# Recommendation tower: embedding gather, pairwise products, two relu layers, top MLP

A Trainium2 kernel in raw Bass, and a series of changes to it. Each change is traced through the code, then its result is given.

The kernel walks 32 groups of four 128-column tiles; groups 0, 1 and the last three are unrolled and the rest run in a loop that steps through three slots. Indirect DMAs gather table rows into `gat`, the sync queue writes them to a DRAM scratch tensor and reads shifted copies back into `first` and `second`, and GpSimd multiplies these into the five chunks of `z`; for group 0 the tensor engine picks the rows and the vector engine multiplies them. The scalar engine rounds `z` into `z_hi`, GpSimd forms the remainder `z_lo`, and the tensor engine accumulates `layer0` into `ps_c` and `layer1` into a ring of six PSUM banks. Scalar and vector engines scale these banks into three `prod` buffers, GpSimd folds them, and the vector engine reduces them into `csum` and then `c1`. Orders between engines come from counting semaphores; in the group bodies most targets are the group number times the increments per group, plus an offset.

## The inputs

The reference program's inputs, by name, type and shape:

~~~text
dense_ctx: float32 [512, 16]
ids: int32 [512, 32]
tbl_0: float32 [1250, 32]
tbl_1: float32 [125000, 32]
tbl_2: float32 [125000, 32]
tbl_3: float32 [125000, 32]
tbl_4: float32 [12500, 32]
tbl_5: float32 [12500, 32]
tbl_6: float32 [1250, 32]
tbl_7: float32 [1250, 32]
tbl_8: float32 [125000, 32]
tbl_9: float32 [12500, 32]
tbl_10: float32 [12500, 32]
tbl_11: float32 [125000, 32]
tbl_12: float32 [12500, 32]
tbl_13: float32 [1000, 32]
tbl_14: float32 [125000, 32]
tbl_15: float32 [1000, 32]
tbl_16: float32 [12500, 32]
tbl_17: float32 [125000, 32]
tbl_18: float32 [1000, 32]
tbl_19: float32 [12500, 32]
tbl_20: float32 [1000, 32]
tbl_21: float32 [1000, 32]
tbl_22: float32 [1000, 32]
tbl_23: float32 [1000, 32]
tbl_24: float32 [1250, 32]
tbl_25: float32 [1000, 32]
tbl_26: float32 [1250, 32]
tbl_27: float32 [1000, 32]
tbl_28: float32 [1000, 32]
tbl_29: float32 [1000, 32]
tbl_30: float32 [1250, 32]
tbl_31: float32 [1250, 32]
W_top1: float32 [272, 512]
b_top1: float32 [512]
W_top2: float32 [512, 256]
b_top2: float32 [256]
W_top3: float32 [256, 1]
L0_rec_filter_0: float32 [1, 1024, 128]
L0_rec_filter_1: float32 [1, 4096, 128]
~~~

## The kernel

This version passes the check below.

~~~python
from contextlib import ExitStack
import numpy as np
import concourse.bass as bass
from concourse import mybir
F32 = mybir.dt.float32
F32R = mybir.dt.float32r
I32 = mybir.dt.int32
U32 = mybir.dt.uint32
ALU = mybir.AluOpType
ACT = mybir.ActivationFunctionType
AX = mybir.AxisListType
B, F, D, N, DENSE = 512, 32, 32, 128, 16
TOP1, TOP2 = 512, 256
STACK = 64 + DENSE + 1
TOP_LOADS = 6
P = 128
BT = P // D
GB = 16
DT = P // GB
TILES = B // BT
TG = 4
GROUPS = TILES // TG
COLS = TG * P
KP = 5
SH = P // F
BANK = 512
HB = BANK // N
NK = F // HB
RING = 6
SLOTS = 3
BUFS = 3
LASTK = KP - 1
WHOLE = 1
SPLIT = KP - WHOLE
WARM_UP = 10
FIRST_ROWS = SLOTS * TG
PICKS = {"first": 0, 0: 1, 1: 2, 2: 3, 3: 4, 4: 5}
PICK_ORDER = (4, 0, 1, 2, 3)
W1_LOADS = 4
ACT_BANKS = ((0, 1, 3, 5, 6),) * TG
DVE_BANKS = tuple(tuple(k for k in range(NK) if k not in a) for a in ACT_BANKS)
FOLD = 6
HALVES = 2
def signals(banks, g, u, k):
    if k < 0:
        g, u, k = (g, u - 1, k + NK) if u else (g.plus(-1), TG - 1, k + NK)
    return g.times(sum(map(len, banks)), sum(map(len, banks[:u])) + sum(x <= k for x in banks[u]))
class Group:
    def __init__(self, i, r):
        self.i, self.r = (i if 0 <= r < SLOTS else i + r // SLOTS), r % SLOTS
    def plus(self, n):
        return Group(self.i, self.r + n)
    def times(self, k, add=0):
        return self.i * (SLOTS * k) + (self.r * k + add)
    def uses(self, k):
        return self.i * k + k
def wait(engine, semaphore, value):
    if not isinstance(value, int) or value > 0:
        engine.wait_ge(semaphore, value)
def over_groups(engine, body):
    body(Group(0, 0), 0)
    body(Group(0, 1), 1)
    loops = (GROUPS - 2) // SLOTS - 1
    with engine.Fori(0, loops) as i:
        for r in range(2, 2 + SLOTS):
            body(Group(i, r), None)
    for g in range(2 + SLOTS * loops, GROUPS):
        body(Group(g // SLOTS, g % SLOTS), g)
LAST = Group((GROUPS - 1) // SLOTS, (GROUPS - 1) % SLOTS)
def tower(nc, ids, bounds, copy_of, ones_of_b, picks, table, dense_x, dense_w, w0a, w0b, w1, wt1, wt2, bt2, wt3, y):
    ctx = ExitStack()
    with ctx:
        def sb(name, shape, dt=F32):
            return ctx.enter_context(nc.sbuf_tensor(name, shape, dt))
        def sem(name):
            return ctx.enter_context(nc.semaphore(name))
        et = nc.dram_tensor("et_scratch", [2 * F, B * D], F32, kind="Internal").ap()
        ids_sb = sb("ids_sb", [P, TILES], I32)
        idf = sb("idf", [P, TILES])
        neg = sb("neg", [P, TILES])
        bounds_sb = sb("bounds_sb", [P, 3])
        rows = sb("rows", [P, TILES + TG], U32)
        rows_now = sb("rows_now", [P, SLOTS, TG], U32)
        gat = sb("gat", [P, SLOTS, TG * D])
        es = sb("es", [P, SLOTS, TG, F])
        first = sb("first", [P, COLS])
        second = sb("second", [P, KP, COLS])
        z = sb("z", [P, KP, COLS])
        z_hi = sb("z_hi", [P, KP, COLS], F32R)
        z_lo = sb("z_lo", [P, KP, COLS], F32R)
        copy_sb = sb("copy_sb", [P, 2])
        picks_sb = sb("picks_sb", [P, BT, 2, P + P // 2])
        c_both = sb("c_both", [P, SLOTS, 2 * COLS], F32R)
        w0_sum = sb("w0_sum", [P, KP, N])
        w0_hi = sb("w0_hi", [P, KP, N], F32R)
        w0_lo = sb("w0_lo", [P, KP, N], F32R)
        w1_hi = sb("w1_hi", [P, F, N], F32R)
        w1_lo = sb("w1_lo", [P, F, N], F32R)
        prod = sb("prod", [P, BUFS, F // 2, N, 2])
        csum = sb("csum", [P, SLOTS, N, TG])
        c1_parts = sb("c1_parts", [P, N, TG])
        c1 = sb("c1", [P, SLOTS, N])
        ones_b = sb("ones_b", [P, GB])
        h0 = sb("h0", [P, B])
        dense_x_sb = sb("dense_x_sb", [STACK, B])
        dense_w_sb = sb("dense_w_sb", [STACK, TOP1])
        dense_x_r = sb("dense_x_r", [STACK, B], F32R)
        dense_w_r = sb("dense_w_r", [STACK, TOP1], F32R)
        h0_hi = sb("h0_hi", [P, B], F32R)
        h0_lo = sb("h0_lo", [P, B], F32R)
        h1 = sb("h1", [P, B])
        c1_end = sb("c1_end", [P, TG, N])
        wt1_sb = sb("wt1_sb", [P, 2, TOP1])
        wt1_hi = sb("wt1_hi", [P, 2, TOP1], F32R)
        wt1_lo = sb("wt1_lo", [P, 2, TOP1], F32R)
        wt2_sb = sb("wt2_sb", [P, TOP1 // P, TOP2])
        bt2_sb = sb("bt2_sb", [P, TOP2 // P])
        wt3_sb = sb("wt3_sb", [P, TOP2 // P])
        y_sb = sb("y_sb", [1, B])
        w1_raw, w0_raw = (prod[:, b, :, :, :].rearrange("p a n t -> p (a n t)").rearrange("p (h n) -> p h n", n=N)
                          for b in (2, 1))
        c_hi, c_lo = c_both[:, :, 0:COLS], c_both[:, :, COLS:2 * COLS]
        w0a_sb = w0_raw[:, 0:KP, :]
        w0b_sb = w0_raw[:, KP:2 * KP, :]
        a1_hi, a1_lo = (x[:, 0:TOP1 // P * HB, :].rearrange("p (k h) n -> p k (h n)", h=HB) for x in (w1_hi, w1_lo))
        a2 = second[:, 0:2, :]
        wt2_hi, wt2_lo = (x[:, 0:2, :].rearrange("p a (k n) -> p (a k) n", n=TOP2) for x in (z_hi, z_lo))
        h1_hi, h1_lo = z_hi[:, 3, :], z_lo[:, 3, :]
        ps_y = ctx.enter_context(nc.psum_tensor("ps_y", [P, RING, BANK], F32))
        ps_c = ctx.enter_context(nc.psum_tensor("ps_c", [P, COLS], F32))
        ps_h1 = ctx.enter_context(nc.psum_tensor("ps_h1", [P, B], F32))
        ids_in = sem("ids_in")
        w0_in = sem("w0_in")
        w1_in = [sem(f"w1_in{n}") for n in range(W1_LOADS)]
        top_in = sem("top_in")
        rows_step = sem("rows_step")
        rows_past = sem("rows_past")
        w_ready = sem("w_ready")
        w1_hi_ready = sem("w1_hi_ready")
        w1_lo_ready = sem("w1_lo_ready")
        picks_zeroed = sem("picks_zeroed")
        picks_in = sem("picks_in")
        picked = sem("picked")
        first_copied = sem("first_copied")
        w0_step = sem("w0_step")
        ones_in = sem("ones_in")
        rows_staged = sem("rows_staged")
        pool_passed = sem("pool_passed")
        sp_passed = sem("sp_passed")
        gathered = [sem(f"gathered{s}") for s in range(SLOTS)]
        et_written = sem("et_written")
        pairs_in = [sem(f"pairs_in{k}") for k in range(KP)]
        es_ready = sem("es_ready")
        z_ready = sem("z_ready")
        z_hi_ready = sem("z_hi_ready")
        z_lo_ready = sem("z_lo_ready")
        l0_done = sem("l0_done")
        c_hi_ready = sem("c_hi_ready")
        c_lo_ready = sem("c_lo_ready")
        first_c_hi = sem("first_c_hi")
        first_c_lo = sem("first_c_lo")
        h0_done = sem("h0_done")
        y_ready = sem("y_ready")
        act_scaled = sem("act_scaled")
        dve_scaled = sem("dve_scaled")
        folded = sem("folded")
        reduced = sem("reduced")
        parts_rectified = sem("parts_rectified")
        c1_ready = sem("c1_ready")
        h1_done = sem("h1_done")
        end_rectified = sem("end_rectified")
        h1_hi_ready = sem("h1_hi_ready")
        h1_ready = sem("h1_ready")
        stacked_rest = sem("stacked_rest")
        h1_lo_ready = sem("h1_lo_ready")
        last_h1_lo = sem("last_h1_lo")
        top_hi_ready = sem("top_hi_ready")
        top_lo_ready = sem("top_lo_ready")
        a1_hi_ready = sem("a1_hi_ready")
        a1_lo_ready = sem("a1_lo_ready")
        mm_top = sem("mm_top")
        act_top = sem("act_top")
        y_out = sem("y_out")
        block = ctx.enter_context(nc.Block())
        def buffer_of(g, u):
            return (TG * g.r + u) % BUFS
        def before(g, u, n=1):
            return (g, u - n) if u >= n else (g.plus(-1), u + TG - n)
        def bank_of(g, u, k):
            return (NK * (TG * g.r + u) + k) % RING
        free = [ps_y[:, bank_of(LAST, TG - 1, k), :] for k in range(NK - RING, NK)]
        ps_a1, ps_a2, ps_out = [ps_c[:, :]] + free[:3], free[3:5], free[5]
        early, late = slice(0, GB * (GROUPS - 1)), slice(GB * (GROUPS - 1), B)
        @block.sync
        def _(sp):
            sp.dma_start(ids_sb[:, :], ids).then_inc(ids_in, 16)
            sp.dma_start(bounds_sb[:, :], bounds).then_inc(ids_in, 16)
            def filters(n):
                fields = slice(n * F // W1_LOADS, (n + 1) * F // W1_LOADS)
                sp.dma_start(w1_raw[:, fields, :], w1[:, fields, :]).then_inc(w1_in[n], 16)
            filters(0)
            sp.dma_start(w0a_sb, w0a).then_inc(w0_in, 16)
            sp.dma_start(w0b_sb, w0b).then_inc(w0_in, 16)
            sp.dma_start(copy_sb[:, :], copy_of).then_inc(w0_in, 16)
            sp.wait_ge(picks_zeroed, 1)
            for q in range(BT):
                sp.dma_start(picks_sb[q * F:(q + 1) * F, q, :, :], picks).then_inc(picks_in, 16)
            sp.dma_start(ones_b[:, :], ones_of_b).then_inc(ones_in, 16)
            sp.wait_ge(gathered[0], 16 * TG)
            for n in range(1, W1_LOADS):
                filters(n)
            def stage(g):
                sp.dma_start(rows_now[:, g.r, :], rows[:, bass.ds(g.times(TG), TG)]).then_inc(rows_staged, 16)
            def pairs(g, following=False):
                cols = g.times(COLS)
                sp.wait_ge(gathered[g.r], g.uses(16 * TG))
                sp.sem_inc(sp_passed, 1)
                if following:
                    stage(g.plus(1))
                for copy in range(2):
                    here = et[copy * F:(copy + 1) * F, bass.ds(cols, COLS)].rearrange("f (b c) -> b f c", b=BT)
                    sp.dma_start(here, gat[:, g.r, :]).then_inc(et_written, 16)
                sp.wait_ge(et_written, g.times(32))
                sp.sem_inc(sp_passed, 1)
                wait(sp, z_ready, g.times(KP))
                sp.sem_inc(sp_passed, 1)
                row = B * D
                lead = et[0:1, bass.ds(cols, COLS)]
                def shifted(rows_on, step):
                    return bass.AP(tensor=lead.tensor, offset=lead.offset + rows_on * row,
                                   ap=[[row, F], [step, SH], [1, COLS]])
                sp.dma_start(first[:, :], shifted(0, 0)).then_inc(pairs_in[0], 16)
                for k in range(KP):
                    sp.dma_start(second[:, k, :], shifted(SH * k, row if k < LASTK else 0)).then_inc(pairs_in[k], 16)
            for g in range(1, SLOTS):
                pairs(Group(0, g))
            sp.wait_ge(rows_step, 10)
            sp.wait_ge(rows_past, 1)
            stage(Group(0, SLOTS))
            sp.dma_start(wt1_sb[:, :, :], wt1[0:2 * P, :].rearrange("(k p) n -> p k n", p=P)).then_inc(top_in, 16)
            sp.dma_start(dense_w_sb[:, :], dense_w).then_inc(top_in, 16)
            sp.dma_start(wt2_sb[:, :, :], wt2.rearrange("(k p) n -> p k n", p=P)).then_inc(top_in, 16)
            sp.dma_start(wt3_sb[:, :], wt3).then_inc(top_in, 16)
            sp.dma_start(bt2_sb[:, :], bt2).then_inc(top_in, 16)
            sp.dma_start(dense_x_sb[:, :], dense_x).then_inc(top_in, 16)
            def body(g, number):
                if number is None or number + SLOTS < GROUPS:
                    pairs(g.plus(SLOTS), number is None or number + SLOTS + 1 < GROUPS)
            over_groups(sp, body)
            sp.wait_ge(act_top, 3)
            sp.dma_start(y, y_sb[:, :]).then_inc(y_out, 16)
            sp.wait_ge(y_out, 16)
        @block.gpsimd
        def _(pool):
            def gather(g, tiles):
                if 0 in tiles:
                    pool.wait_ge(es_ready, g.times(1, 1 - SLOTS))
                    wait(pool, et_written, g.times(32, -32 * SLOTS))
                    pool.wait_ge(rows_staged, g.times(16, 16 * (1 - SLOTS)))
                    pool.sem_inc(pool_passed, 1)
                for u in tiles:
                    pool.indirect_dma_start(
                        out=gat[:, g.r, u * D:(u + 1) * D], out_offset=None, in_=table,
                        in_offset=bass.IndirectOffsetOnAxis(ap=rows_now[:, g.r, u:u + 1], axis=0),
                    ).then_inc(gathered[g.r], 16)
            def split_z(g, k):
                pool.wait_ge(z_hi_ready, g.times(SPLIT, k + 1 - WHOLE))
                wait(pool, l0_done, g.times(1))
                nc.gpsimd.tensor_tensor(z_lo[:, k, :], z[:, k, :], z_hi[:, k, :].bitcast(F32),
                                        ALU.subtract).then_inc(z_lo_ready, 1)
            def multiply(g, k):
                pool.wait_ge(pairs_in[k], g.times(32 if k == 0 else 16))
                if k < WHOLE:
                    wait(pool, l0_done, g.times(1))
                else:
                    wait(pool, z_lo_ready, g.times(SPLIT, k + 1 - KP))
                nc.gpsimd.tensor_tensor(z[:, k, :], first[:, :], second[:, k, :], ALU.mult).then_inc(z_ready, 1)
            def fold(g, u):
                last_bank = 2 * FOLD // HB - 1
                pool.wait_ge(act_scaled, signals(ACT_BANKS, g, u, last_bank))
                pool.wait_ge(dve_scaled, signals(DVE_BANKS, g, u, last_bank))
                buf = buffer_of(g, u)
                low, high = prod[:, buf, 0:FOLD // 2, :, :], prod[:, buf, FOLD // 2:FOLD, :, :]
                nc.gpsimd.tensor_tensor(high, high, low, ALU.add).then_inc(folded, 1)
            nc.gpsimd.memset(picks_sb[:, :, :, :], 0.0).then_inc(picks_zeroed, 1)
            pool.wait_ge(rows_step, 5)
            for n in range(FIRST_ROWS):
                pool.indirect_dma_start(
                    out=gat[:, n // TG, n % TG * D:(n % TG + 1) * D], out_offset=None, in_=table,
                    in_offset=bass.IndirectOffsetOnAxis(ap=rows[:, n:n + 1], axis=0),
                ).then_inc(gathered[n // TG], 16)
            Z_AT_FIRST = {0: ((1, 0), (1, 1), (1, 2)), 1: ((1, 3), (1, 4)), 3: ((2, 0),)}
            Z_LO_AT_FIRST = {1: (1,), 2: (2, 3, 4)}
            Z_AT = {0: ((1, 1), (1, 2), (1, 3)), 1: ((1, 4),), 3: ((2, 0),)}
            Z_LO_AT = {1: (1, 2), 2: (3, 4)}
            def body(g, number):
                more = number is None or number + 1 < GROUPS
                for u in range(TG):
                    products = (Z_AT_FIRST if number == 0 else Z_AT).get(u, ())
                    splits = (Z_LO_AT_FIRST if number == 0 else Z_LO_AT).get(u, ()) if more else ()
                    for n in range(max(len(products), len(splits))):
                        if n < len(products) and (number is None or number + products[n][0] < GROUPS):
                            multiply(g.plus(products[n][0]), products[n][1])
                        if n < len(splits):
                            split_z(g.plus(1), splits[n])
                    if u >= 2 and (number is None or number + SLOTS < GROUPS):
                        gather(g.plus(SLOTS), ((0,), (1, 2, 3))[u - 2])
                    fold(g, u)
                    if number == GROUPS - 1 and u < 3:
                        low, whole, high, rounded = remainders[u]
                        pool.wait_ge(top_hi_ready, rounded)
                        nc.gpsimd.tensor_tensor(low, whole, high.bitcast(F32), ALU.subtract).then_inc(top_lo_ready, 1)
            remainders = ((wt1_lo[:, :, :], wt1_sb[:, :, :], wt1_hi[:, :, :], 1), (wt2_lo, wt2_sb[:, :, :], wt2_hi, 4),
                          (h0_lo[:, :], h0[:, :], h0_hi[:, :], 5))
            over_groups(pool, body)
            pool.wait_ge(h1_ready, 1)
            pool.wait_ge(h1_hi_ready, 1)
            nc.gpsimd.tensor_tensor(h1_lo[:, early], h1[:, early], h1_hi[:, early].bitcast(F32),
                                    ALU.subtract).then_inc(h1_lo_ready, 1)
        @block.scalar
        def _(act):
            def split_z(g, k):
                act.wait_ge(z_ready, g.times(KP, k + 1))
                wait(act, l0_done, g.times(1))
                nc.scalar.activation(z_hi[:, k, :], z[:, k, :], ACT.Copy,
                                     scale=copy_sb[:, 0:1] if k == LASTK else 1.0).then_inc(z_hi_ready, 1)
            def rectify_first(tiles, hi_ready):
                act.wait_ge(l0_done, 1)
                cols = slice(tiles.start * P, tiles.stop * P)
                nc.scalar.activation(c_hi[:, 0, cols], ps_c[:, cols], ACT.Relu).then_inc(hi_ready, 1)
            def rectify_hi(g):
                act.wait_ge(l0_done, g.times(1, 1))
                if not isinstance(g.i, int) or g.i > 0:
                    act.wait_ge(h0_done, g.times(1, 1 - SLOTS))
                nc.scalar.activation(c_hi[:, g.r, :], ps_c[:, :], ACT.Relu).then_inc(c_hi_ready, 1)
            def rectify_parts(g):
                act.wait_ge(reduced, g.times(TG * HALVES, TG * HALVES))
                wait(act, c1_ready, g.times(1))
                nc.scalar.activation(c1_parts[:, :, :], csum[:, g.r, :, :], ACT.Relu).then_inc(parts_rectified, 1)
            def round_top(out, whole):
                nc.scalar.activation(out, whole, ACT.Copy).then_inc(top_hi_ready, 1)
            def rectify_end(u):
                act.wait_ge(reduced, LAST.times(TG * HALVES, (u + 1) * HALVES))
                nc.scalar.activation(c1_end[:, u, :], csum[:, LAST.r, :, u], ACT.Relu).then_inc(end_rectified, 1)
            def scale(g, u, k):
                if k == ACT_BANKS[u][0]:
                    if u == 0:
                        act.wait_ge(es_ready, g.times(1, 1))
                    wait(act, reduced, g.times(TG * HALVES, (u + 1 - BUFS) * HALVES))
                act.wait_ge(y_ready, g.times(TG * NK, u * NK + k + 1))
                for j in range(HB):
                    h = HB * k + j
                    last = nc.scalar.activation(prod[:, buffer_of(g, u), h // 2, :, h % 2],
                                                ps_y[:, bank_of(g, u, k), j * N:(j + 1) * N], ACT.Copy,
                                                scale=es[:, g.r, u, h:h + 1])
                last.then_inc(act_scaled, 1)
            def round_w1(banks):
                for k in banks:
                    act.wait_ge(w1_in[k * W1_LOADS // NK], 16)
                    nc.scalar.activation(w1_hi[:, k * HB:(k + 1) * HB, :], w1_raw[:, k * HB:(k + 1) * HB, :],
                                         ACT.Copy).then_inc(w1_hi_ready, 1)
            round_w1((0, 1))
            act.wait_ge(picked, 1)
            nc.scalar.activation(first[:, :], ps_y[:, PICKS["first"], :], ACT.Copy).then_inc(first_copied, 1)
            act.wait_ge(w0_in, 48)
            act.wait_ge(z_ready, 1)
            nc.scalar.activation(z_hi[:, LASTK, :], z[:, LASTK, :], ACT.Copy, scale=copy_sb[:, 0:1]).then_inc(z_hi_ready, SPLIT)
            round_w1((2, 3, 4, 5))
            rectify_first(slice(0, 1), first_c_hi)
            rectify_first(slice(1, TG), c_hi_ready)
            round_w1((6, 7))
            def body(g, number):
                more = number is None or number + 1 < GROUPS
                for u in range(TG):
                    for k in range(NK):
                        if number == 0 and (u, k) == (2, 0):
                            act.wait_ge(w1_lo_ready, NK)
                        if k in ACT_BANKS[u]:
                            scale(g, u, k)
                        for (n, chunk), at in (Z_HI_AT_FIRST if number == 0 else Z_HI_AT).items():
                            if at == (u, k) and (number is None or number + n < GROUPS):
                                split_z(g.plus(n), chunk)
                        if (u, k) == (1, 6) and number != 0:
                            rectify_parts(g.plus(-1))
                        if number == GROUPS - 1 and (u, k) == (0, 4):
                            act.wait_ge(top_in, TOP_LOADS * 16)
                            act.wait_ge(l0_done, GROUPS)
                            round_top(wt1_hi[:, :, :], wt1_sb[:, :, :])
                        if number == GROUPS - 1 and (u, k) == (0, 7):
                            round_top(dense_x_r[:, :], dense_x_sb[:, :])
                        if number == GROUPS - 1 and (u, k) == (1, 2):
                            round_top(dense_w_r[:, :], dense_w_sb[:, :])
                        if number == GROUPS - 1 and (u, k) == (1, 4):
                            round_top(wt2_hi, wt2_sb[:, :, :])
                        if number == GROUPS - 1 and (u, k) == (2, 1):
                            act.wait_ge(h0_done, GROUPS)
                            round_top(h0_hi[:, :], h0[:, :])
                        if number == GROUPS - 1 and (u, k) in ((2, 7), (3, 5)):
                            rectify_end(u - 2)
                        if more and (u, k) == (3, 1):
                            rectify_hi(g.plus(1))
            Z_HI_AT_FIRST = {(1, 1): (0, 5), (1, 2): (0, 7), (1, 3): (1, 1), (1, 4): (1, 5)}
            Z_HI_AT = {(1, 1): (0, 3), (1, 2): (0, 5), (1, 3): (1, 0), (1, 4): (1, 5)}
            over_groups(act, body)
            act.wait_ge(h1_done, GROUPS - 1)
            nc.scalar.activation(h1_hi[:, early], ps_h1[:, early], ACT.Copy).then_inc(h1_hi_ready, 1)
            nc.scalar.activation(h1[:, early], ps_h1[:, early], ACT.Copy).then_inc(h1_ready, 1)
            rectify_end(2)
            rectify_end(3)
            act.wait_ge(h1_done, GROUPS)
            nc.scalar.activation(h1_hi[:, late], ps_h1[:, late], ACT.Copy).then_inc(h1_hi_ready, 1)
            for j in range(TOP1 // P):
                act.wait_ge(mm_top, j + 1)
                nc.scalar.activation(a1_hi[:, j, :], ps_a1[j], ACT.Relu).then_inc(a1_hi_ready, 1)
            for j in range(TOP2 // P):
                act.wait_ge(mm_top, 5 + j)
                nc.scalar.activation(a2[:, j, :], ps_a2[j], ACT.Relu, bias=bt2_sb[:, j:j + 1]).then_inc(act_top, 1)
            act.wait_ge(mm_top, 7)
            nc.scalar.activation(y_sb[:, :], ps_out[0:1, :], ACT.Copy).then_inc(act_top, 1)
        @block.vector
        def _(dve):
            nc.vector.memset(rows[:, TILES:TILES + TG], 0).then_inc(rows_past, 1)
            dve.wait_ge(ids_in, 32)
            for part, at in ((slice(0, FIRST_ROWS), 0), (slice(FIRST_ROWS, TILES), 5)):
                nc.vector.tensor_copy(idf[:, part], ids_sb[:, part]).then_inc(rows_step, 1)
                dve.wait_ge(rows_step, at + 1)
                nc.vector.tensor_scalar(neg[:, part], idf[:, part], 0.0, bounds_sb[:, 1:2], ALU.is_lt,
                                        ALU.mult).then_inc(rows_step, 1)
                dve.wait_ge(rows_step, at + 2)
                nc.vector.tensor_tensor(idf[:, part], idf[:, part], neg[:, part], ALU.add).then_inc(rows_step, 1)
                dve.wait_ge(rows_step, at + 3)
                nc.vector.tensor_scalar(neg[:, part], idf[:, part], 0.0, bounds_sb[:, 0:1], ALU.max,
                                        ALU.min).then_inc(rows_step, 1)
                dve.wait_ge(rows_step, at + 4)
                nc.vector.tensor_scalar(rows[:, part], neg[:, part], bounds_sb[:, 2:3], None, ALU.add).then_inc(rows_step, 1)
            dve.wait_ge(w0_in, 48)
            nc.vector.tensor_tensor(w0_sum[:, :, :], w0a_sb, w0b_sb, ALU.add).then_inc(w0_step, 1)
            dve.wait_ge(w0_step, 1)
            nc.vector.tensor_copy(w0_hi[:, :, :], w0_sum[:, :, :]).then_inc(w0_step, 1)
            dve.wait_ge(w0_step, 2)
            nc.vector.tensor_tensor(w0_lo[:, 0:LASTK, :], w0_sum[:, 0:LASTK, :], w0_hi[:, 0:LASTK, :].bitcast(F32),
                                    ALU.subtract).then_inc(w_ready, 1)
            nc.vector.scalar_tensor_tensor(out=w0_lo[:, LASTK, :], in0=w0_hi[:, LASTK, :].bitcast(F32), scalar=copy_sb[:, 1:2],
                                           in1=w0_sum[:, LASTK, :], op0=ALU.mult, op1=ALU.add).then_inc(w_ready, 1)
            def turn(g):
                dve.wait_ge(gathered[g.r], g.uses(16 * TG))
                nc.vector.transpose(es[:, g.r, :, :], gat[:, g.r, :].rearrange("p (u o d) -> p o u d", u=TG, d=DT)).then_inc(es_ready, 1)
            def multiply_picked(k, place):
                dve.wait_ge(picked, place)
                nc.vector.tensor_tensor(z[:, k, :], first[:, :], ps_y[:, PICKS[k], :], ALU.mult).then_inc(z_ready, 1)
            def rest_first(tiles, lo_ready):
                dve.wait_ge(first_c_hi, 1)
                dve.wait_ge(c_hi_ready, 1)
                cols = slice(tiles.start * P, tiles.stop * P)
                nc.vector.scalar_tensor_tensor(out=c_lo[:, 0, cols], in0=ps_c[:, cols], scalar=0.0,
                                               in1=c_hi[:, 0, cols].bitcast(F32),
                                               op0=ALU.max, op1=ALU.subtract).then_inc(lo_ready, 1)
            def rest_c(g):
                dve.wait_ge(c_hi_ready, g.times(1, 1))
                nc.vector.scalar_tensor_tensor(out=c_lo[:, g.r, :], in0=ps_c[:, :], scalar=0.0, in1=c_hi[:, g.r, :].bitcast(F32),
                                               op0=ALU.max, op1=ALU.subtract).then_inc(c_lo_ready, 1)
            def sum_h0(g):
                dve.wait_ge(c_lo_ready, g.times(1, 1))
                nc.vector.tensor_reduce(
                    h0[:, bass.ds(g.times(GB), GB)],
                    c_both[:, g.r, :].bitcast(F32).rearrange("p (o b d) -> p b o d", b=GB, d=DT),
                    AX.XY, ALU.add).then_inc(h0_done, 1)
            def scale(g, u, k):
                if k == DVE_BANKS[u][0]:
                    if u == 0:
                        dve.wait_ge(es_ready, g.times(1, 1))
                    wait(dve, reduced, g.times(TG * HALVES, (u + 1 - BUFS) * HALVES))
                dve.wait_ge(y_ready, g.times(TG * NK, u * NK + k + 1))
                fields = slice(HB * k, HB * (k + 1))
                pairs = slice(HB // 2 * k, HB // 2 * (k + 1))
                nc.vector.tensor_tensor(
                    prod[:, buffer_of(g, u), pairs, :, :],
                    ps_y[:, bank_of(g, u, k), :].rearrange("p (a n t) -> p a n t", n=N, t=2),
                    es[:, g.r, u, fields].rearrange("p (a t) -> p a t", t=2).unsqueeze(2).to_broadcast([P, HB // 2, N, 2]),
                    ALU.mult).then_inc(dve_scaled, 1)
            def reduce(g, u, half):
                if half == 0:
                    dve.wait_ge(folded, g.times(TG, u + 1))
                    dve.wait_ge(act_scaled, signals(ACT_BANKS, g, u, NK - 1))
                    dve.wait_ge(dve_scaled, signals(DVE_BANKS, g, u, NK - 1))
                maps = slice(half * N // HALVES, (half + 1) * N // HALVES)
                nc.vector.tensor_reduce(csum[:, g.r, maps, u], prod[:, buffer_of(g, u), FOLD // 2:F // 2, maps, :].rearrange("p a n t -> p n a t"),
                                        AX.XY, ALU.add).then_inc(reduced, 1)
            def add_parts(g):
                dve.wait_ge(parts_rectified, g.times(1, 1))
                nc.vector.tensor_reduce(c1[:, g.r, :], c1_parts[:, :, :], AX.X, ALU.add).then_inc(c1_ready, 1)
            def rest_w1(k):
                dve.wait_ge(w1_hi_ready, k + 1)
                part = slice(k * HB, (k + 1) * HB)
                nc.vector.tensor_tensor(w1_lo[:, part, :], w1_raw[:, part, :],
                                        w1_hi[:, part, :].bitcast(F32), ALU.subtract).then_inc(w1_lo_ready, 1)
            rest_w1(0)
            rest_w1(1)
            dve.wait_ge(first_copied, 1)
            for place, k in enumerate(PICK_ORDER):
                multiply_picked(k, place + 2)
                if place in (2, 3):
                    rest_w1(place)
            dve.wait_ge(z_hi_ready, SPLIT)
            nc.vector.tensor_tensor(z_lo[:, LASTK, :], z[:, LASTK, :], z_hi[:, LASTK, :].bitcast(F32),
                                    ALU.subtract).then_inc(z_lo_ready, SPLIT)
            turn(Group(0, 0))
            rest_w1(4)
            rest_w1(5)
            rest_first(slice(0, 1), first_c_lo)
            rest_first(slice(1, TG), c_lo_ready)
            def stack_rest(rounded, whole, at, rows):
                dve.wait_ge(top_hi_ready, at)
                nc.vector.tensor_tensor(rounded[rows, :], whole[rows, :], rounded[rows, :].bitcast(F32),
                                        ALU.subtract).then_inc(stacked_rest, 1)
            def body(g, number):
                more = number is None or number + 1 < GROUPS
                for u in range(TG):
                    for k in range(NK):
                        if number == 0 and u == 0 and k in (0, 3):
                            rest_w1({0: 6, 3: 7}[k])
                        if k in DVE_BANKS[u]:
                            scale(g, u, k)
                        if number == 0 and (u, k) == (1, 2):
                            sum_h0(g)
                        closing = number == GROUPS - 1 and u == 3
                        if k == 2 and closing:
                            reduce(g, 2, 0)
                        elif k == 2 and not (number == 0 and u < 2):
                            reduce(*before(g, u, 2), 1)
                        if (u, k) == (2, 4) and number != 0:
                            add_parts(g.plus(-1))
                        if k == 6 and closing:
                            reduce(g, 2, 1)
                        elif k == 6 and not (number == 0 and u == 0):
                            reduce(*before(g, u), 0)
                        if number == GROUPS - 1 and (u, k) == (2, 7):
                            reduce(g, 1, 1)
                        if number != 0 and (u, k) == (0, 4):
                            sum_h0(g)
                        if number == GROUPS - 1 and (u, k) == (1, 3):
                            stack_rest(dense_x_r, dense_x_sb, 2, slice(32, 32 + DENSE))
                        if number == GROUPS - 1 and (u, k) == (2, 3):
                            stack_rest(dense_w_r, dense_w_sb, 3, slice(64, STACK))
                        if more and (u, k) == (2, 3):
                            turn(g.plus(1))
                        if more and (u, k) == (3, 3):
                            rest_c(g.plus(1))
            over_groups(dve, body)
            for half in range(HALVES):
                reduce(LAST, TG - 1, half)
            dve.wait_ge(h1_hi_ready, 2)
            nc.vector.tensor_tensor(h1_lo[:, late], ps_h1[:, late], h1_hi[:, late].bitcast(F32),
                                    ALU.subtract).then_inc(last_h1_lo, 1)
            for j in range(TOP1 // P):
                dve.wait_ge(a1_hi_ready, j + 1)
                nc.vector.scalar_tensor_tensor(out=a1_lo[:, j, :], in0=ps_a1[j], scalar=0.0, in1=a1_hi[:, j, :].bitcast(F32),
                                               op0=ALU.max, op1=ALU.subtract).then_inc(a1_lo_ready, 1)
        @block.tensor
        def _(pe):
            def layer0(g, k, number=None):
                if k == 0:
                    wait(pe, c_lo_ready, g.times(1))
                if k < WHOLE or (number == 0 and k < LASTK):
                    if number == 0:
                        pe.wait_ge(z_ready, PICK_ORDER.index(k) + 1)
                    else:
                        pe.wait_ge(z_ready, g.times(KP, k + 1))
                    nc.tensor.matmul(ps_c[:, :], w0_sum[:, k, :], z[:, k, :].rearrange("p (b o d) -> p o b d", b=GB, d=DT),
                                     start=(k == 0), stop=False)
                    return
                pe.wait_ge(z_lo_ready, g.times(SPLIT, k + 1 - WHOLE))
                high, low = (x[:, k, :].rearrange("p (b o d) -> p o b d", b=GB, d=DT) for x in (z_hi, z_lo))
                if k == LASTK:
                    nc.tensor.matmul(ps_c[:, :], w0_lo[:, k, :], low, start=False, stop=True).then_inc(l0_done, 1)
                    return
                nc.tensor.matmul(ps_c[:, :], w0_hi[:, k, :], high, start=(k == 0), stop=False)
                nc.tensor.matmul(ps_c[:, :], w0_lo[:, k, :], high, start=False, stop=False)
                nc.tensor.matmul(ps_c[:, :], w0_hi[:, k, :], low, start=False, stop=False)
            def layer1(g, u, k, number, parts=("hi", "lo")):
                if number is None or number > 0 or NK * u + k >= RING:
                    wait(pe, act_scaled, signals(ACT_BANKS, g, u, k - RING))
                    wait(pe, dve_scaled, signals(DVE_BANKS, g, u, k - RING))
                if number == 0 and u == 0:
                    pe.wait_ge(w1_lo_ready, k + 1)
                out = ps_y[:, bank_of(g, u, k), :]
                hi, lo = (x[:, g.r, u * P:(u + 1) * P] for x in (c_hi, c_lo))
                w_hi, w_lo = (x[:, k * HB:(k + 1) * HB, :].rearrange("p h n -> p (h n)") for x in (w1_hi, w1_lo))
                if "hi" in parts:
                    nc.tensor.matmul(out, hi, w_hi, start=True, stop=False)
                    nc.tensor.matmul(out, hi, w_lo, start=False, stop=False)
                if "lo" not in parts:
                    return
                if number == 0 and u == 0 and k == 0:
                    pe.wait_ge(first_c_lo, 1)
                elif k == 0 and u == (1 if number == 0 else 0):
                    pe.wait_ge(c_lo_ready, g.times(1, 1))
                nc.tensor.matmul(out, lo, w_hi, start=False, stop=True).then_inc(y_ready, 1)
            def sum_h1(g):
                pe.wait_ge(c1_ready, g.times(1, 1))
                nc.tensor.matmul(ps_h1[:, bass.ds(g.times(GB), GB)], c1[:, g.r, :], ones_b[:, :],
                                 start=True, stop=True).then_inc(h1_done, 1)
            pe.wait_ge(ones_in, 16)
            pe.wait_ge(w_ready, 2)
            for n in range(WARM_UP):
                nc.tensor.matmul(ps_y[:, 0, :], w0_hi[:, 0, :], w0_hi[:, 0:BANK // N, :].rearrange("p k n -> p (k n)"),
                                 start=True, stop=True)
            pe.wait_ge(picks_in, 16 * BT)
            pe.wait_ge(gathered[0], 16 * TG)
            for load in ("first",) + PICK_ORDER:
                table_of, shift = {"first": (1, 0), LASTK: (1, P // 2)}.get(load) or (0, 16 * load)
                for q in range(BT):
                    last = nc.tensor.matmul(ps_y[:, PICKS[load], q * P:(q + 1) * P], picks_sb[:, q, table_of, shift:shift + P],
                                            gat[:, 0, :], start=True, stop=True)
                last.then_inc(picked, 1)
            for k in range(KP):
                layer0(Group(0, 0), k, 0)
            Z_USED_AT_FIRST = ((1, 1), (1, 6), (2, 2), (2, 5), (2, 7))
            Z_USED_AT = ((0, 6), (1, 6), (2, 1), (2, 4), (2, 6))
            def body(g, number):
                more = number is None or number + 1 < GROUPS
                z_used_at = Z_USED_AT_FIRST if number == 0 else Z_USED_AT
                for u in range(TG):
                    if number == 0 and u == 0:
                        pe.wait_ge(first_c_hi, 1)
                    elif u == (1 if number == 0 else 0):
                        pe.wait_ge(c_hi_ready, g.times(1, 1))
                    for k in range(NK):
                        if number == 0 and u == 0 and k < 2:
                            layer1(g, u, k, number, ("hi",))
                            if k == 1:
                                layer1(g, u, 0, number, ("lo",))
                                layer1(g, u, 1, number, ("lo",))
                        else:
                            layer1(g, u, k, number)
                        if more and (u, k) in z_used_at:
                            layer0(g.plus(1), z_used_at.index((u, k)))
                        if (u, k) == (3, 3) and number != 0:
                            sum_h1(g.plus(-1))
                        if number == GROUPS - 1 and (u, k) == (3, 5):
                            pe.wait_ge(c_lo_ready, GROUPS)
                            pe.wait_ge(top_lo_ready, 3)
                            pe.wait_ge(stacked_rest, 2)
                            top_start(0)
            def top_start(j):
                cols = slice(j * P, (j + 1) * P)
                nc.tensor.matmul(ps_a1[j], dense_w_r[:, cols], dense_x_r[:, :], start=True, stop=False)
                nc.tensor.matmul(ps_a1[j], wt1_hi[:, 0, cols], h0_hi[:, :], start=False, stop=False)
                nc.tensor.matmul(ps_a1[j], wt1_lo[:, 0, cols], h0_hi[:, :], start=False, stop=False)
                nc.tensor.matmul(ps_a1[j], wt1_hi[:, 0, cols], h0_lo[:, :], start=False, stop=False)
            def add_h1(j, columns, weights, values, stop):
                return nc.tensor.matmul(ps_a1[j][:, columns], weights[:, 1, j * P:(j + 1) * P], values[:, columns],
                                        start=False, stop=stop)
            def sum_end(u):
                pe.wait_ge(end_rectified, u + 1)
                return nc.tensor.matmul(ps_h1[:, late], c1_end[:, u, :], ones_b[:, :], start=(u == 0), stop=(u == TG - 1))
            over_groups(pe, body)
            for j in range(1, TOP1 // P):
                pe.wait_ge(act_scaled, signals(ACT_BANKS, LAST, TG - 1, NK - RING + j - 1))
                pe.wait_ge(dve_scaled, signals(DVE_BANKS, LAST, TG - 1, NK - RING + j - 1))
                top_start(j)
            pe.wait_ge(h1_hi_ready, 1)
            for j in range(TOP1 // P):
                add_h1(j, early, wt1_hi, h1_hi, False)
                add_h1(j, early, wt1_lo, h1_hi, False)
            pe.wait_ge(h1_lo_ready, 1)
            for j in range(TOP1 // P):
                add_h1(j, early, wt1_hi, h1_lo, False)
            sum_end(0)
            sum_end(1)
            sum_end(2)
            sum_end(3).then_inc(h1_done, 1)
            pe.wait_ge(h1_hi_ready, 2)
            for j in range(TOP1 // P):
                add_h1(j, late, wt1_hi, h1_hi, False)
                add_h1(j, late, wt1_lo, h1_hi, False)
            pe.wait_ge(last_h1_lo, 1)
            for j in range(TOP1 // P):
                add_h1(j, late, wt1_hi, h1_lo, True).then_inc(mm_top, 1)
            pe.wait_ge(act_scaled, signals(ACT_BANKS, LAST, TG - 1, NK - 1))
            pe.wait_ge(dve_scaled, signals(DVE_BANKS, LAST, TG - 1, NK - 1))
            for k in range(TOP1 // P):
                pe.wait_ge(a1_hi_ready, k + 1)
                for j in range(TOP2 // P):
                    cols = slice(j * P, (j + 1) * P)
                    nc.tensor.matmul(ps_a2[j], wt2_hi[:, k, cols], a1_hi[:, k, :], start=(k == 0), stop=False)
                    nc.tensor.matmul(ps_a2[j], wt2_lo[:, k, cols], a1_hi[:, k, :], start=False, stop=False)
                pe.wait_ge(a1_lo_ready, k + 1)
                for j in range(TOP2 // P):
                    last = nc.tensor.matmul(ps_a2[j], wt2_hi[:, k, j * P:(j + 1) * P], a1_lo[:, k, :],
                                            start=False, stop=(k == TOP1 // P - 1))
                    if k == TOP1 // P - 1:
                        last.then_inc(mm_top, 1)
            for k in range(TOP2 // P):
                pe.wait_ge(act_top, k + 1)
                last = nc.tensor.matmul(ps_out[0:1, :], wt3_sb[:, k:k + 1], a2[:, k, :],
                                        start=(k == 0), stop=(k == TOP2 // P - 1))
            last.then_inc(mm_top, 1)
def filters_by_bank(w1):
    w = w1.reshape(NK, HB, N, N).transpose(2, 0, 1, 3)
    out = np.empty((N, NK, HB * N), w1.dtype)
    for k in range(NK):
        bank = w[:, k]
        if k in DVE_BANKS[0]:
            bank = bank.reshape(N, HB // 2, 2, N).transpose(0, 1, 3, 2)
        out[:, k] = bank.reshape(N, HB * N)
    return out.reshape(N, F, N)
def row_picks():
    step, same = (np.zeros((F, P + P // 2), np.float32) for _ in range(2))
    for p in range(P + P // 2):
        step[(p // SH + p % SH) % F, p] = 1
        same[p // SH % F, p] = 1
    return np.stack([step, same], 1)
def pair_rows():
    a = np.full((F, SH, KP), F * F)
    b = np.full((F, SH, KP), F * F)
    for k in range(KP):
        for s in range(SH):
            dist = SH * k + (s if k < LASTK else 0)
            if k == LASTK and s == SH - 1:
                continue
            for h in range(F):
                m = (h + dist) % F
                if dist < F // 2 or (dist == F // 2 and h < F // 2):
                    a[h, s, k] = F * h + m
                    if dist:
                        b[h, s, k] = F * m + h
    return a.reshape(P, KP), b.reshape(P, KP)
def stacked(rows, last):
    out = np.zeros((STACK, rows.shape[1]), np.float32)
    for at in (0, 32, 64):
        out[at:at + DENSE] = rows
    for at in (0, 64):
        out[at + DENSE] = last
    return out
def kernel(**inputs):
    import concourse.bacc as bacc
    from concourse.bass_utils import run_bass_kernel_spmd
    x = {name: np.asarray(a) for name, a in inputs.items()}
    tables = [x[f"tbl_{f}"] for f in range(F)]
    counts = np.array([t.shape[0] for t in tables])
    bases = np.cumsum(counts) - counts
    rows_a, rows_b = pair_rows()
    w0 = np.concatenate([x["L0_rec_filter_0"][0], np.zeros((1, N), np.float32)])
    arrays = {
        "ids": np.ascontiguousarray(x["ids"].reshape(GROUPS, BT, TG, F).transpose(1, 3, 0, 2).reshape(P, TILES)),
        "bounds": np.tile(np.stack([counts - 1, counts, bases], 1).astype(np.float32), (BT, 1)),
        "copy_of": np.tile(np.array([[0, 0], [1, 0], [0, -1], [0, 0]], np.float32), (F, 1)),
        "ones_of_b": np.kron(np.eye(GB, dtype=np.float32), np.ones((DT, 1), np.float32)),
        "picks": row_picks(),
        "table": np.concatenate(tables),
        "dense_x": stacked(x["dense_ctx"].T, np.ones((1, B), np.float32)),
        "dense_w": stacked(x["W_top1"][2 * P:], x["b_top1"][None, :]),
        "w0a": w0[rows_a],
        "w0b": w0[rows_b],
        "w1": filters_by_bank(x["L0_rec_filter_1"][0]),
        "wt1": x["W_top1"],
        "wt2": x["W_top2"],
        "bt2": np.ascontiguousarray(x["b_top2"].reshape(TOP2 // P, P).T),
        "wt3": np.ascontiguousarray(x["W_top3"].reshape(TOP2 // P, P).T),
    }
    nc = bacc.Bacc("TRN2", target_bir_lowering=False, num_devices=1)
    args = [nc.dram_tensor(n, a.shape, mybir.dt.from_np(a.dtype), kind="ExternalInput").ap() for n, a in arrays.items()]
    y = nc.dram_tensor("y", (1, B), F32, kind="ExternalOutput").ap()
    tower(nc, *args, y)
    r = run_bass_kernel_spmd(nc, [arrays], core_ids=[0])
    return r.results[0]["y"].reshape(B, 1)
~~~

## The check

Each version is built for the chip and then run in the instruction-level simulator with its race detector on. The run must end, and the outputs must be finite and agree with the reference within bounds. A version can fail by a data race (a PSUM bank conflict among them), a semaphore race, a deadlock, NaN or inf, wrong values, a read of memory that it has not written, or a refusal by the build. The simulator fills memory that was never written with NaN and refuses most reads of bytes that still belong to an earlier tile.

## Change 1, to the kernel above

~~~diff
--- before.py
+++ after.py
@@ -30,7 +30,7 @@
 SLOTS = 3
 BUFS = 3
 LASTK = KP - 1
-WHOLE = 1
+WHOLE = 0
 SPLIT = KP - WHOLE
 WARM_UP = 10
 FIRST_ROWS = SLOTS * TG
@@ -275,6 +275,11 @@
                 else:
                     wait(pool, z_lo_ready, g.times(SPLIT, k + 1 - KP))
                 nc.gpsimd.tensor_tensor(z[:, k, :], first[:, :], second[:, k, :], ALU.mult).then_inc(z_ready, 1)
+            def rectify_parts(g):
+                pool.wait_ge(reduced, g.times(TG * HALVES, TG * HALVES))
+                wait(pool, c1_ready, g.times(1))
+                pool.sem_inc(pool_passed, 1)
+                nc.gpsimd.tensor_scalar(c1_parts[:, :, :], csum[:, g.r, :, :], 0.0, None, ALU.max).then_inc(parts_rectified, 1)
             def fold(g, u):
                 last_bank = 2 * FOLD // HB - 1
                 pool.wait_ge(act_scaled, signals(ACT_BANKS, g, u, last_bank))
@@ -289,10 +294,10 @@
                     out=gat[:, n // TG, n % TG * D:(n % TG + 1) * D], out_offset=None, in_=table,
                     in_offset=bass.IndirectOffsetOnAxis(ap=rows[:, n:n + 1], axis=0),
                 ).then_inc(gathered[n // TG], 16)
-            Z_AT_FIRST = {0: ((1, 0), (1, 1), (1, 2)), 1: ((1, 3), (1, 4)), 3: ((2, 0),)}
-            Z_LO_AT_FIRST = {1: (1,), 2: (2, 3, 4)}
-            Z_AT = {0: ((1, 1), (1, 2), (1, 3)), 1: ((1, 4),), 3: ((2, 0),)}
-            Z_LO_AT = {1: (1, 2), 2: (3, 4)}
+            Z_AT_FIRST = {0: ((1, 0), (1, 1), (1, 2)), 1: ((1, 3), (1, 4)), 3: ((2, 0), (2, 1))}
+            Z_LO_AT_FIRST = {1: (0, 1), 2: (2, 3, 4)}
+            Z_AT = {0: ((1, 2), (1, 3)), 1: ((1, 4),), 3: ((2, 0), (2, 1))}
+            Z_LO_AT = {0: (0, 1), 1: (2, 3), 2: (4,)}
             def body(g, number):
                 more = number is None or number + 1 < GROUPS
                 for u in range(TG):
@@ -304,8 +309,10 @@
                         if n < len(splits):
                             split_z(g.plus(1), splits[n])
                     if u >= 2 and (number is None or number + SLOTS < GROUPS):
-                        gather(g.plus(SLOTS), ((0,), (1, 2, 3))[u - 2])
+                        gather(g.plus(SLOTS), ((0, 1), (2, 3))[u - 2])
                     fold(g, u)
+                    if u == 1 and number != 0:
+                        rectify_parts(g.plus(-1))
                     if number == GROUPS - 1 and u < 3:
                         low, whole, high, rounded = remainders[u]
                         pool.wait_ge(top_hi_ready, rounded)
@@ -333,10 +340,6 @@
                 if not isinstance(g.i, int) or g.i > 0:
                     act.wait_ge(h0_done, g.times(1, 1 - SLOTS))
                 nc.scalar.activation(c_hi[:, g.r, :], ps_c[:, :], ACT.Relu).then_inc(c_hi_ready, 1)
-            def rectify_parts(g):
-                act.wait_ge(reduced, g.times(TG * HALVES, TG * HALVES))
-                wait(act, c1_ready, g.times(1))
-                nc.scalar.activation(c1_parts[:, :, :], csum[:, g.r, :, :], ACT.Relu).then_inc(parts_rectified, 1)
             def round_top(out, whole):
                 nc.scalar.activation(out, whole, ACT.Copy).then_inc(top_hi_ready, 1)
             def rectify_end(u):
@@ -380,8 +383,6 @@
                         for (n, chunk), at in (Z_HI_AT_FIRST if number == 0 else Z_HI_AT).items():
                             if at == (u, k) and (number is None or number + n < GROUPS):
                                 split_z(g.plus(n), chunk)
-                        if (u, k) == (1, 6) and number != 0:
-                            rectify_parts(g.plus(-1))
                         if number == GROUPS - 1 and (u, k) == (0, 4):
                             act.wait_ge(top_in, TOP_LOADS * 16)
                             act.wait_ge(l0_done, GROUPS)
@@ -399,8 +400,8 @@
                             rectify_end(u - 2)
                         if more and (u, k) == (3, 1):
                             rectify_hi(g.plus(1))
-            Z_HI_AT_FIRST = {(1, 1): (0, 5), (1, 2): (0, 7), (1, 3): (1, 1), (1, 4): (1, 5)}
-            Z_HI_AT = {(1, 1): (0, 3), (1, 2): (0, 5), (1, 3): (1, 0), (1, 4): (1, 5)}
+            Z_HI_AT_FIRST = {(1, 0): (0, 3), (1, 1): (0, 5), (1, 2): (0, 7), (1, 3): (1, 1), (1, 4): (1, 5), (2, 0): (3, 4), (2, 1): (3, 7)}
+            Z_HI_AT = {(2, 0): (3, 4), (2, 1): (3, 7), (1, 2): (0, 2), (1, 3): (0, 5), (1, 4): (1, 5)}
             over_groups(act, body)
             act.wait_ge(h1_done, GROUPS - 1)
             nc.scalar.activation(h1_hi[:, early], ps_h1[:, early], ACT.Copy).then_inc(h1_hi_ready, 1)
@@ -615,8 +616,8 @@
                 last.then_inc(picked, 1)
             for k in range(KP):
                 layer0(Group(0, 0), k, 0)
-            Z_USED_AT_FIRST = ((1, 1), (1, 6), (2, 2), (2, 5), (2, 7))
-            Z_USED_AT = ((0, 6), (1, 6), (2, 1), (2, 4), (2, 6))
+            Z_USED_AT_FIRST = ((1, 3), (1, 6), (2, 2), (2, 5), (2, 7))
+            Z_USED_AT = ((1, 1), (1, 4), (2, 1), (2, 4), (2, 6))
             def body(g, number):
                 more = number is None or number + 1 < GROUPS
                 z_used_at = Z_USED_AT_FIRST if number == 0 else Z_USED_AT
~~~

The change sets `WHOLE` to 0 so that chunk 0 of `z` is split like the others, moves `rectify_parts` from the scalar engine to GpSimd, and shifts the product, split, gather and `layer0` positions. Two things are to be checked: whether `rectify_parts` finds `csum` complete and `c1_parts` free, and whether group 1's `multiply` overwrites `z` only after group 0's `layer0` has read it.

`reduce` adds one to `reduced` for each half tile, eight per group and in tile order. The GpSimd `rectify_parts(g)` waits for `g.times(TG * HALVES, TG * HALVES)`, which is 8(g+1), so the whole `csum` slot is written. `add_parts` alone reads `c1_parts` and adds one to `c1_ready` per group; the wait for g covers the previous read. This place holds.

In group 0, `layer0` takes the branch `number == 0 and k < LASTK`, so the tensor engine reads `z[:, 0, :]` itself after `z_ready` reaches 2. It signals only with `l0_done`, at chunk 4. With `WHOLE = 0` and `SPLIT` 5, `multiply` for group 1, chunk 0 waits for `g.times(SPLIT, k + 1 - KP)` = 1 on `z_lo_ready`. The vector engine raises that count by 5 in one step after subtracting chunk 4, which depends on the products and `z_hi` and on no `layer0` matmul.

`pairs_in[0]` adds the sync queue's waits on `gathered`, `et_written` and `z_ready` 5, none of which needs a `layer0` matmul. GpSimd may therefore write `z[:, 0, :]` while the first `layer0` matmul still reads it: a data race on `z`.

Verdict: it fails with a data race.

Result: the version failed with a data race.

~~~text
RaceCondition: Single-core race (core 0)
WRITE(z) without proper synchronization with prior op READ(z) which is PE instruction #35, but this WRITE is only synchronized with PE instructions through #34.
Prior Instruction I-2972 :  PE Matmult wait:S[z_ready]>=2 out=[dt.float32@ps_c_set:[[512, 128], [1, 512]]] in=[dt.float32@z_set:[[2560, 128], [8, 4], [32, 16], [1, 8]], dt.float32@w0_sum_set:[[640, 128], [1, 128]]] start_tensor_calc=True stop_tensor_calc=False tile_size=(128, 128) tile_position=(0, 0) 
Current Instruction I-352 :  PL TensorTensor wait:S[z_lo_ready]>=1 out=[dt.float32@z_set:[[2560, 128], [1, 512]]] in=[dt.float32@first_set:[[512, 128], [1, 512]], dt.float32@second_set:[[2560, 128], [1, 512]]] op=AluOpType.mult  update:S[z_ready]++1
~~~

## Change 2, to the kernel above

~~~diff
--- before.py
+++ after.py
@@ -30,7 +30,7 @@
 SLOTS = 3
 BUFS = 3
 LASTK = KP - 1
-WHOLE = 1
+WHOLE = 0
 SPLIT = KP - WHOLE
 WARM_UP = 10
 FIRST_ROWS = SLOTS * TG
@@ -270,11 +270,16 @@
                                         ALU.subtract).then_inc(z_lo_ready, 1)
             def multiply(g, k):
                 pool.wait_ge(pairs_in[k], g.times(32 if k == 0 else 16))
-                if k < WHOLE:
+                if k < WHOLE or (isinstance(g.i, int) and g.times(1) == 1):
                     wait(pool, l0_done, g.times(1))
                 else:
                     wait(pool, z_lo_ready, g.times(SPLIT, k + 1 - KP))
                 nc.gpsimd.tensor_tensor(z[:, k, :], first[:, :], second[:, k, :], ALU.mult).then_inc(z_ready, 1)
+            def rectify_parts(g):
+                pool.wait_ge(reduced, g.times(TG * HALVES, TG * HALVES))
+                wait(pool, c1_ready, g.times(1))
+                pool.sem_inc(pool_passed, 1)
+                nc.gpsimd.tensor_scalar(c1_parts[:, :, :], csum[:, g.r, :, :], 0.0, None, ALU.max).then_inc(parts_rectified, 1)
             def fold(g, u):
                 last_bank = 2 * FOLD // HB - 1
                 pool.wait_ge(act_scaled, signals(ACT_BANKS, g, u, last_bank))
@@ -289,10 +294,10 @@
                     out=gat[:, n // TG, n % TG * D:(n % TG + 1) * D], out_offset=None, in_=table,
                     in_offset=bass.IndirectOffsetOnAxis(ap=rows[:, n:n + 1], axis=0),
                 ).then_inc(gathered[n // TG], 16)
-            Z_AT_FIRST = {0: ((1, 0), (1, 1), (1, 2)), 1: ((1, 3), (1, 4)), 3: ((2, 0),)}
-            Z_LO_AT_FIRST = {1: (1,), 2: (2, 3, 4)}
-            Z_AT = {0: ((1, 1), (1, 2), (1, 3)), 1: ((1, 4),), 3: ((2, 0),)}
-            Z_LO_AT = {1: (1, 2), 2: (3, 4)}
+            Z_AT_FIRST = {0: ((1, 0), (1, 1), (1, 2)), 1: ((1, 3), (1, 4)), 3: ((2, 0), (2, 1))}
+            Z_LO_AT_FIRST = {1: (0, 1), 2: (2, 3, 4)}
+            Z_AT = {0: ((1, 2), (1, 3)), 1: ((1, 4),), 3: ((2, 0), (2, 1))}
+            Z_LO_AT = {0: (0, 1), 1: (2, 3), 2: (4,)}
             def body(g, number):
                 more = number is None or number + 1 < GROUPS
                 for u in range(TG):
@@ -304,8 +309,10 @@
                         if n < len(splits):
                             split_z(g.plus(1), splits[n])
                     if u >= 2 and (number is None or number + SLOTS < GROUPS):
-                        gather(g.plus(SLOTS), ((0,), (1, 2, 3))[u - 2])
+                        gather(g.plus(SLOTS), ((0, 1), (2, 3))[u - 2])
                     fold(g, u)
+                    if u == 1 and number != 0:
+                        rectify_parts(g.plus(-1))
                     if number == GROUPS - 1 and u < 3:
                         low, whole, high, rounded = remainders[u]
                         pool.wait_ge(top_hi_ready, rounded)
@@ -333,10 +340,6 @@
                 if not isinstance(g.i, int) or g.i > 0:
                     act.wait_ge(h0_done, g.times(1, 1 - SLOTS))
                 nc.scalar.activation(c_hi[:, g.r, :], ps_c[:, :], ACT.Relu).then_inc(c_hi_ready, 1)
-            def rectify_parts(g):
-                act.wait_ge(reduced, g.times(TG * HALVES, TG * HALVES))
-                wait(act, c1_ready, g.times(1))
-                nc.scalar.activation(c1_parts[:, :, :], csum[:, g.r, :, :], ACT.Relu).then_inc(parts_rectified, 1)
             def round_top(out, whole):
                 nc.scalar.activation(out, whole, ACT.Copy).then_inc(top_hi_ready, 1)
             def rectify_end(u):
@@ -380,8 +383,6 @@
                         for (n, chunk), at in (Z_HI_AT_FIRST if number == 0 else Z_HI_AT).items():
                             if at == (u, k) and (number is None or number + n < GROUPS):
                                 split_z(g.plus(n), chunk)
-                        if (u, k) == (1, 6) and number != 0:
-                            rectify_parts(g.plus(-1))
                         if number == GROUPS - 1 and (u, k) == (0, 4):
                             act.wait_ge(top_in, TOP_LOADS * 16)
                             act.wait_ge(l0_done, GROUPS)
@@ -399,8 +400,8 @@
                             rectify_end(u - 2)
                         if more and (u, k) == (3, 1):
                             rectify_hi(g.plus(1))
-            Z_HI_AT_FIRST = {(1, 1): (0, 5), (1, 2): (0, 7), (1, 3): (1, 1), (1, 4): (1, 5)}
-            Z_HI_AT = {(1, 1): (0, 3), (1, 2): (0, 5), (1, 3): (1, 0), (1, 4): (1, 5)}
+            Z_HI_AT_FIRST = {(1, 0): (0, 3), (1, 1): (0, 5), (1, 2): (0, 7), (1, 3): (1, 1), (1, 4): (1, 5), (2, 0): (3, 4), (2, 1): (3, 7)}
+            Z_HI_AT = {(2, 0): (3, 4), (2, 1): (3, 7), (1, 2): (0, 2), (1, 3): (0, 5), (1, 4): (1, 5)}
             over_groups(act, body)
             act.wait_ge(h1_done, GROUPS - 1)
             nc.scalar.activation(h1_hi[:, early], ps_h1[:, early], ACT.Copy).then_inc(h1_hi_ready, 1)
@@ -615,8 +616,8 @@
                 last.then_inc(picked, 1)
             for k in range(KP):
                 layer0(Group(0, 0), k, 0)
-            Z_USED_AT_FIRST = ((1, 1), (1, 6), (2, 2), (2, 5), (2, 7))
-            Z_USED_AT = ((0, 6), (1, 6), (2, 1), (2, 4), (2, 6))
+            Z_USED_AT_FIRST = ((1, 3), (1, 6), (2, 2), (2, 5), (2, 7))
+            Z_USED_AT = ((1, 1), (1, 4), (2, 1), (2, 4), (2, 6))
             def body(g, number):
                 more = number is None or number + 1 < GROUPS
                 z_used_at = Z_USED_AT_FIRST if number == 0 else Z_USED_AT
~~~

The change sets `WHOLE` to 0, moves `rectify_parts` to GpSimd, reschedules products, splits and `layer0`, and makes `multiply` wait on `l0_done` for group 1. Two things are to be checked: whether every `multiply` overwrites a chunk of `z` only after its last reader in the previous group, and whether the new order of waits across GpSimd, scalar and tensor engines is free of a cycle.

Group 0's chunks 0 to 3 of `z` are read by matmuls, and chunk 4 reaches its matmul through `z_hi` and `z_lo`. All five group 1 products wait for `l0_done` 1, raised by the last of these matmuls; the Trainium skill (TensorE: Matmul & The Clock Gate) states that matmuls complete in program order. From group 1 on, `layer0` does not read `z` itself, but `z_hi` and `z_lo`. `multiply(g, k)` waits for `z_lo_ready` 5g+k-4, exactly chunk k of group g-1, and that GpSimd split had waited for the scalar split. Every overwrite is ordered.

In later bodies `layer0` waits at (1,1), (1,4), (2,1), (2,4), (2,6). GpSimd splits chunks 0 and 1 at `u` 0 from scalar work of the previous body, chunks 2 and 3 at `u` 1 from scalar (0,2) and (0,5), chunk 4 at `u` 2 from (1,5). In front stand `fold(g, 0)` and `fold(g, 1)`, needing banks up to (0,2) and (1,2), and `rectify_parts`, needing the vector reduction at (1,2).

Scalar (3,4) needs a product behind `fold(g, 2)` and `l0_done` from (2,6). Body 0, with splits at `u` 1 and 2 and `layer0` from (1,3) to (2,7), needs the same folds. Each wait looks back, so no cycle forms.

Verdict: it passes the check.

Result: the version passed the check.

## Change 3, on top of change 2

~~~diff
--- before.py
+++ after.py
@@ -30,7 +30,7 @@
 SLOTS = 3
 BUFS = 3
 LASTK = KP - 1
-WHOLE = 0
+WHOLE = 1
 SPLIT = KP - WHOLE
 WARM_UP = 10
 FIRST_ROWS = SLOTS * TG
~~~

The change sets `WHOLE` back to 1, which makes `SPLIT` 4, and leaves the position tables and the GpSimd `rectify_parts` as they are. Two things are to be checked: whether the increments of `z_hi_ready` and `z_lo_ready` per group match the `SPLIT` that their waits assume, and whether `z[:, 0, :]` stays unchanged until `layer0` has read it.

With `WHOLE = 1`, `SPLIT` is 4. The scalar engine raises `z_hi_ready` by `SPLIT`, 4, for group 0. `Z_HI_AT_FIRST` still lists chunks 0 to 4 of group 1, five increments where the waits assume four. `Z_LO_AT_FIRST` still sends chunk 0 to the GpSimd `split_z`, whose wait is `g.times(SPLIT, k + 1 - WHOLE)` = 4, already met by group 0. Its other wait, `l0_done` 1, also concerns group 0.

The only path from GpSimd's `multiply` of group 1, chunk 0 to that subtraction was `z_ready`, the scalar split, then `z_hi_ready`. No semaphore now orders the read of `z[:, 0, :]` after its GpSimd write: a data race on `z`. A Q7 core here reads only partitions of `z` it wrote itself, but the race detector does not take queue order as synchronization between two GpSimd compute instructions, and the same subtraction also reads `z_hi[:, 0, :]`, which the scalar engine may not have written. The `z` conflict does not depend on timing, because its write always stands earlier on GpSimd's own queue.

At the second place `multiply` for chunk 0 waits for `l0_done` g, so no later product overwrites the chunk before `layer0` reads it. The missing order on the way in decides.

Verdict: it fails with a data race.

Result: the version failed with a data race.

~~~text
RaceCondition: Single-core race (core 0)
READ(z) without proper synchronization with prior op WRITE(z) which is Pool instruction #19, but this READ is only synchronized with Pool instructions through #5.
Prior Instruction I-352 :  PL TensorTensor wait:S[l0_done]>=1 out=[dt.float32@z_set:[[2560, 128], [1, 512]]] in=[dt.float32@first_set:[[512, 128], [1, 512]], dt.float32@second_set:[[2560, 128], [1, 512]]] op=AluOpType.mult  update:S[z_ready]++1
Current Instruction I-367 :  PL TensorTensor wait:S[l0_done]>=1 out=[dt.float32r@z_lo_set:[[2560, 128], [1, 512]]] in=[dt.float32@z_set:[[2560, 128], [1, 512]], dt.float32@z_hi_set:[[2560, 128], [1, 512]]] op=AluOpType.subtract  update:S[z_lo_ready]++1
~~~

## Change 4, on top of change 2

~~~diff
--- before.py
+++ after.py
@@ -616,8 +616,8 @@
                 last.then_inc(picked, 1)
             for k in range(KP):
                 layer0(Group(0, 0), k, 0)
-            Z_USED_AT_FIRST = ((1, 3), (1, 6), (2, 2), (2, 5), (2, 7))
-            Z_USED_AT = ((1, 1), (1, 4), (2, 1), (2, 4), (2, 6))
+            Z_USED_AT_FIRST = ((1, 1), (1, 6), (2, 2), (2, 5), (2, 7))
+            Z_USED_AT = ((0, 6), (1, 6), (2, 1), (2, 4), (2, 6))
             def body(g, number):
                 more = number is None or number + 1 < GROUPS
                 z_used_at = Z_USED_AT_FIRST if number == 0 else Z_USED_AT
~~~

The change moves `layer0` for chunk 0 earlier in `Z_USED_AT_FIRST` and, in `Z_USED_AT`, chunk 0 earlier and chunk 1 later. Two things are to be checked: whether the `z_lo_ready` count for chunk 0 can be reached without any `layer1` result that the tensor engine issues after that wait, and whether `ps_c` has been read by `rest_c` before chunk 0 overwrites it.

In bodies after the first, chunk 0 stands at (0,6) and waits for `z_lo_ready` 5(g+1)+1. GpSimd makes that split at `u` 0, before `fold(g, 0)`; its `z_hi` comes from the scalar engine at (3,4) of the previous body. In front on GpSimd stand `multiply(g+1, 2)`, which needs group g's splits, and `fold(g-1, 3)`, which needs banks up to (3,2) of the previous group. All of these are issued before (0,6).

In body 0 chunk 0 stands at (1,1). Its split follows `fold(g, 0)`, needing banks up to (0,2), and `multiply` for chunk 3, needing `l0_done` 1; its `z_hi` comes from scalar (0,3). No bank after (1,1) is involved. Chunk 1 keeps (1,6) in body 0; in later bodies it moves from (1,4) to (1,6) and only waits later than before.

For `ps_c`, `layer0` with `k == 0` waits for `c_lo_ready` g+1 when it serves group g+1. `rest_c(g)` raises that count in the previous body at (3,3), after `c_hi_ready`, so both readers are done. For group 0 `rest_first` raises it, and the tensor engine waited for `first_c_lo` too. Both places hold.

Verdict: it passes the check.

Result: the version passed the check.
